# A change to a kernel

A Trainium2 kernel in Tile for eight cores. Each change is traced through the code before it is run; then its result is given, and at the end why.

## The inputs

From the reference program:

~~~python
kernel_name = 'mk_macaron_d1_jaxref_r8_de7a00'
~~~

The reference program's inputs, by name, type and shape, before any split over the cores:

~~~text
L0_attn_x: bfloat16 [8, 256, 128]
L0_attn_w_q: bfloat16 [128, 128]
L0_attn_w_k: bfloat16 [128, 128]
L0_attn_w_v: bfloat16 [128, 128]
L0_attn_w_o: bfloat16 [128, 128]
L0_ffn_Wg: bfloat16 [128, 8]
L0_ffn_bg: bfloat16 [8]
L0_ffn_W1: bfloat16 [8, 128, 512]
L0_ffn_b1: bfloat16 [8, 512]
L0_ffn_W2: bfloat16 [8, 512, 128]
L0_ffn_b2: bfloat16 [8, 128]
L0_ffn_gamma: bfloat16 [128]
L0_ffn_beta: bfloat16 [128]
~~~

## The kernel

This version passes the check below.

~~~python
from contextlib import ExitStack
import ml_dtypes
import numpy as np
import concourse.bass as bass
import concourse.tile as tile
from concourse import mybir
F32 = mybir.dt.float32
BF16 = mybir.dt.bfloat16
ALU = mybir.AluOpType
ACTF = mybir.ActivationFunctionType
EPS = 1e-5
LOOK = 0.7
LIM = {"ph": 3, "pa": 3, "py": 3, "p2": 2}
LAT = {
    ("PE", "DVE"): 200, ("PE", "ACT"): 200, ("PE", "PE"): 70,
    ("DVE", "DVE"): 127, ("DVE", "PE"): 284, ("DVE", "ACT"): 130, ("DVE", "PL"): 155,
    ("ACT", "PE"): 280, ("ACT", "DVE"): 142, ("ACT", "ACT"): 130, ("ACT", "PL"): 155,
    ("PL", "DVE"): 75, ("PL", "PE"): 220, ("PL", "ACT"): 110, ("PL", "PL"): 75,
}
def clock(t):
    return 1.63 if t < 4950 else 0.81 if t < 8365 else 1.0
class Op:
    def __init__(self, eng, dur, fn, deps, at, bias, alloc, idx):
        self.on = eng if isinstance(eng, dict) else {eng: dur}
        self.eng = next(iter(self.on))
        self.dur = self.on[self.eng]
        self.fn, self.deps, self.at, self.bias, self.alloc, self.idx = fn, deps, at, bias, alloc, idx
        self.succ, self.users, self.rank, self.end = [], [], 0.0, None
class Sched:
    def __init__(self):
        self.ops, self.wr, self.rd = [], {}, {}
        self.bias = 0
    def add(self, eng, dur, fn, r=(), w=(), at=0, alloc=None, after=(), bias=None, lag=0):
        deps = set(after)
        for k in r:
            deps.add(self.wr[k])
        for k in w:
            if k in self.wr:
                deps.add(self.wr[k])
            deps.update(self.rd.get(k, ()))
        op = Op(eng, dur, fn, deps, at, self.bias if bias is None else bias, alloc, len(self.ops))
        op.lag = lag
        for d in deps:
            d.succ.append(op)
        for k in r:
            self.rd.setdefault(k, []).append(op)
            self.wr[k].users.append(op)
        for k in w:
            self.wr[k] = op
            self.rd[k] = []
        self.ops.append(op)
        return op
    def emit(self, plan, filler=None):
        for op, e, b in plan:
            self.bank = b
            if op is None:
                filler(b)
            elif len(op.on) > 1:
                op.fn(e)
            else:
                op.fn()
    def plan(self, filler, fill_from=0):
        for op in reversed(self.ops):
            op.rank = op.dur + max([s.rank + LAT[op.eng, s.eng] for s in op.succ], default=0)
        free = {e: 0.0 for e in ("PE", "DVE", "ACT", "PL")}
        todo = sorted(self.ops, key=lambda o: -(o.rank + o.bias))
        banks = [None] * 8
        def released(b):
            o = banks[b]
            if o is None:
                return 0.0
            us = [o] + o.users
            if any(u.end is None for u in us):
                return None
            return max(o.end, *[u.end + (180 if u.eng != "PE" else 0) for u in us])
        t = 0.0
        plan = []
        while todo:
            started = False
            nxt = []
            for e in ("DVE", "ACT", "PL", "PE"):
                if free[e] > t:
                    nxt.append(free[e])
                    continue
                soon = []
                for op in todo:
                    if e not in op.on:
                        continue
                    if any(d.end is None for d in op.deps):
                        continue
                    rdy = max([op.at] + [d.end + LAT[d.eng, e] + op.lag for d in op.deps])
                    if op.alloc:
                        rel = [released(b) for b in range(8)]
                        live = {banks[b] for b, r in enumerate(rel) if r is None}
                        if sum(o.alloc == op.alloc for o in live) >= LIM[op.alloc]:
                            continue
                        if op.alloc == "p2":
                            free_b = [(max(rel[b], rel[b + 1]), b) for b in (0, 2, 4, 6)
                                      if rel[b] is not None and rel[b + 1] is not None]
                        else:
                            free_b = [(r, b) for b, r in enumerate(rel) if r is not None]
                        if not free_b:
                            continue
                        r0, b0 = min(free_b)
                        rdy = max(rdy, r0)
                    if rdy > t:
                        nxt.append(rdy)
                        soon.append((rdy, op.rank + op.bias))
                        continue
                    if e == "PL" and any(r < t + LOOK * op.on[e] and p > op.rank + op.bias + 1000 for r, p in soon):
                        continue
                    if op.alloc:
                        banks[b0] = op
                        if op.alloc == "p2":
                            banks[b0 + 1] = op
                    op.eng, op.dur = e, op.on[e]
                    plan.append((op, e, b0 if op.alloc else None))
                    op.end = t + op.dur * (clock(t) if e == "PE" else 1.0)
                    free[e] = op.end
                    nxt.append(op.end)
                    todo.remove(op)
                    started = True
                    break
                else:
                    if e == "PE" and filler and t >= fill_from:
                        ok = [b for b in range(8) if (released(b) is not None and released(b) <= t)]
                        if not ok:
                            continue
                        plan.append((None, e, min(ok, key=released)))
                        free[e] = t + 66 * clock(t)
                        nxt.append(free[e])
            t = min(x for x in nxt if x > t)
            assert t < 2e5, [(o.eng, o.idx, o.alloc, [d.idx for d in o.deps if d.end is None]) for o in todo[:40]]
        return plan
def input_shard_spec():
    return {"L0_attn_x": (("core_a", "core_b", "hbm"), None, None)}
def _rope_table():
    ang = np.array([1.0, 10.0, 100.0, 1000.0], dtype=np.float32)
    th = (np.arange(256, dtype=np.float32)[None, :] * ang[:, None]).astype(np.float64)
    c, s = np.cos(th), np.sin(th)
    out = np.zeros((128, 2, 256), dtype=np.float32)
    for p in range(128):
        i = (p % 8) // 2
        out[p, 0] = c[i]
        out[p, 1] = -s[i] if p % 2 == 0 else s[i]
    out = out.reshape(128, 2, 2, 128).transpose(0, 2, 1, 3)
    return np.ascontiguousarray(out).reshape(128, 512)
def _masks():
    m = np.zeros((128, 4, 128), dtype=np.float32)
    for p in range(128):
        m[p, (p % 32) // 8] = 1.0
    return m.reshape(128, 512).astype(ml_dtypes.bfloat16)
def _eyes():
    c = np.zeros((128, 3, 128), dtype=np.float32)
    c[:, 0] = np.eye(128)
    c[:, 1] = np.eye(128)
    c[127, 1, :] -= 1.0
    c[:, 2] = np.eye(128) - 1.0 / 128.0
    return c.reshape(128, 384).astype(ml_dtypes.bfloat16)
def kernel(tc, ins, outs):
    nc = tc.nc
    out = outs[0]
    v, s, g, pe = nc.vector, nc.scalar, nc.gpsimd, nc.tensor
    ET = mybir.EngineType
    rope_d = nc.inline_tensor(_rope_table(), name="rope_tab")
    mask_d = nc.inline_tensor(_masks(), name="head_masks")
    eye_d = nc.inline_tensor(_eyes(), name="eyes")
    with ExitStack() as st:
        cp = st.enter_context(tc.sbuf_pool(name="const", bufs=1))
        wp = st.enter_context(tc.sbuf_pool(name="work", bufs=1))
        pp = st.enter_context(tc.psum_pool(name="psum", bufs=1))
        st.enter_context(tc.manual_schedule(engines={ET.PE, ET.DVE, ET.Activation, ET.Pool, ET.SP}))
        W1, W2 = ins["L0_ffn_W1"], ins["L0_ffn_W2"]
        x_sb = cp.tile([128, 2, 128], BF16, name="x_sb")
        w1_sb = cp.tile([128, 8, 512], BF16, name="w1_sb")
        w1r = cp.tile([128, 2, 512], BF16, name="w1r")
        w1p = cp.tile([128, 8, 512], BF16, name="w1p")
        w2_sb = cp.tile([128, 8, 4, 128], BF16, name="w2_sb")
        wg_bf = cp.tile([128, 8], BF16, name="wg_bf")
        bg_bf = cp.tile([128, 8], BF16, name="bg_bf")
        b2_sb = cp.tile([8, 128], BF16, name="b2_sb")
        pad = cp.tile([128, 3, 128], BF16, name="pad")
        b1z = cp.tile([128, 2, 512], BF16, name="b1z")
        ones = cp.tile([128, 128], BF16, name="ones")
        gam = cp.tile([128, 128], BF16, name="gam")
        bet = cp.tile([128, 128], BF16, name="bet")
        rope = cp.tile([128, 2, 2, 128], F32, name="rope")
        msk = cp.tile([128, 4, 128], BF16, name="msk")
        eyes = cp.tile([128, 3, 128], BF16, name="eyes_sb")
        idb, mm, cen = eyes[:, 0, :], eyes[:, 1, :], eyes[:, 2, :]
        id32 = cp.tile([128, 128], F32, name="id32")
        idp = cp.tile([128, 128], BF16, name="idp")
        wraw = cp.tile([128, 4, 128], BF16, name="wraw")
        S = Sched()
        again = False
        def A(*args, **kw):
            return S.add(*args, **kw)
        def load1(e0, e1):
            nc.sync.dma_start(out=w1_sb[:, e0:e1, :], in_=W1[e0:e1].rearrange("e p h -> p e h"))
        def load2(e0, e1):
            nc.sync.dma_start(out=w2_sb[:, e0:e1], in_=W2[e0:e1].rearrange("e (p j) d -> p e j d", j=4))
        nc.sync.dma_start(out=x_sb[:], in_=ins["L0_attn_x"][0].rearrange("(t p) d -> p t d", t=2))
        nc.sync.dma_start(out=eyes[:], in_=eye_d[:, :].rearrange("p (a b) -> p a b", a=3))
        load1(0, 1)
        load1(1, 3)
        nc.sync.dma_start(out=w1p[127:128, :, :], in_=ins["L0_ffn_b1"][:, :].unsqueeze(0))
        load1(3, 5)
        g.memset(b1z[:], 0.0)
        g.memset(ones[:], 1.0)
        nc.sync.dma_start(out=b1z[0:1, :, :], in_=ins["L0_ffn_b1"][6:8, :].unsqueeze(0))
        nc.sync.dma_start(out=wg_bf[:], in_=ins["L0_ffn_Wg"][:, :])
        nc.sync.dma_start(out=bg_bf[:], in_=ins["L0_ffn_bg"][:].unsqueeze(0).broadcast_to((128, 8)))
        load2(0, 2)
        load1(5, 8)
        nc.sync.dma_start(out=w1r[:], in_=W1[6:8, 127, :].unsqueeze(0).broadcast_to((128, 2, 512)))
        load2(2, 5)
        load2(5, 8)
        nc.sync.dma_start(out=b2_sb[:], in_=ins["L0_ffn_b2"][:, :])
        nc.sync.dma_start(out=gam[:], in_=ins["L0_ffn_gamma"][:].unsqueeze(0).broadcast_to((128, 128)))
        nc.sync.dma_start(out=bet[:], in_=ins["L0_ffn_beta"][:].unsqueeze(0).broadcast_to((128, 128)))
        for i, n in enumerate("qkvo"):
            nc.sync.dma_start(out=wraw[:, i, :], in_=ins[f"L0_attn_w_{n}"][:, :])
        nc.sync.dma_start(out=rope[:], in_=rope_d[:, :].rearrange("p (t a c) -> p t a c", t=2, a=2))
        nc.sync.dma_start(out=msk[:], in_=mask_d[:, :].rearrange("p (a b) -> p a b", a=4))
        AT = dict(x=2130, eyes=2500, w1_0=3100, w1_1=3900, w1_3=4700, wg=4800, bg=4850, w2_0=5700, w1_5=6900, w1r=7700,
                  w2_2=8900, w2_5=10100, b2=10150, gam=10300, bet=10500, wq=10700, wk=10900, wv=11100, wo=11300, rope=12700,
                  msk=13100)
        mhalf = cp.tile([128, 1], F32, name="mhalf")
        eps = cp.tile([128, 1], F32, name="eps")
        zero = cp.tile([128, 512], BF16, name="zero")
        wg32 = cp.tile([128, 8], F32, name="wg32")
        hg = cp.tile([128, 128], F32, name="hg")
        hb = cp.tile([128, 128], F32, name="hb")
        wT = cp.tile([128, 6, 128], BF16, name="wT")
        va = cp.tile([128, 2, 16, 9], BF16, name="va")
        pT = cp.tile([128, 2, 2, 16, 128], BF16, name="pT")
        fin = [cp.tile([128, 128], BF16, name=f"fin{t}") for t in range(2)]
        ok = cp.tile([128, 32], BF16, name="ok")
        okn = cp.tile([1, 1], F32, name="okn")
        okall = cp.tile([1, 8, 1], F32, name="okall")
        oka = cp.tile([1, 1], F32, name="oka")
        oki = cp.tile([1, 1], mybir.dt.int32, name="oki")
        xnT, rkx, x1, x3 = {}, {}, {}, {}
        for t in range(2):
            rkx[t] = cp.tile([128, 4, 128], BF16, name=f"rkx{t}")
            x1[t] = wp.tile([128, 128], F32, name=f"x1_{t}")
            x3[t] = wp.tile([128, 128], F32, name=f"x3_{t}")
            for k in (1, 2):
                xnT[k, t] = cp.tile([128, 128], BF16, name=f"xnT{k}{t}")
        s.preload_act_table(ACTF.Gelu)
        v.memzero(zero[:])
        g.memset(mhalf[:], -0.5)
        g.memset(eps[:], EPS)
        A("DVE", 280, lambda: None, w=["zero"], bias=1e6)
        A("PL", 900, lambda: None, w=["b1z"], bias=1e6)
        A("PL", 30, lambda: None, w=["mhalf"], bias=1e6)
        A("ACT", 1283, lambda: None, w=["tab"], bias=1e6)
        for k, t in ((1, 0), (1, 1)):
            A("DVE", 141, lambda k=k, t=t: v.memset(xnT[k, t][96:128, :], 1.0), w=[f"xnT{k}{t}"], bias=1e5)
        for t in range(2):
            A("PL", 600, lambda t=t: g.memset(rkx[t][:], 0.0), w=[f"rkx{t}"])
        A("PL", 300, lambda: g.memset(va[:], 1.0), w=["va0", "va1"])
        for t in range(2):
            A("PL", 141, lambda t=t: g.memset(xnT[2, t][96:128, :], 1.0), w=[f"xnT2{t}"])
        A("PL", 230, lambda: g.tensor_copy(out=id32[:], in_=idb), w=["id32"], at=AT["eyes"], bias=1e5)
        ia, ib = (t_.rearrange("p (a b) -> p a b", b=2) for t_ in (idp[:], idb))
        A("PL", 250, lambda: g.tensor_copy(out=ia[:, :, 0], in_=ib[:, :, 1]), w=["idp0"], at=AT["eyes"])
        A("PL", 250, lambda: g.tensor_copy(out=ia[:, :, 1], in_=ib[:, :, 0]), w=["idp1"], at=AT["eyes"])
        A("PL", 130, lambda: g.tensor_copy(out=wg32[:], in_=wg_bf[:]), w=["wg32"], at=AT["wg"])
        A("PL", 470, lambda: g.tensor_scalar(out=hg[:], in0=gam[:], scalar1=0.5, scalar2=None, op0=ALU.mult), w=["hg"],
          at=AT["gam"])
        A("PL", 470, lambda: g.tensor_scalar(out=hb[:], in0=bet[:], scalar1=0.5, scalar2=None, op0=ALU.mult), w=["hb"],
          at=AT["bet"])
        bank = [pp.tile([128, 512], F32, name=f"bank{b}") for b in range(8)]
        def filler(b):
            pe.matmul(bank[b][:, 0:128], zero[:, 0:128], zero[:, 0:128], start=True, stop=True)
        T = {}
        U = {"PL": 0}
        def W(shape, dt, nm):
            if not (again and nm in T):
                T[nm] = wp.tile(shape, dt, name=nm)
            return T[nm]
        def P(shape, nm):
            n = int(np.prod(shape[1:]))
            ap = bank[S.bank][0:shape[0], 0:n]
            if len(shape) == 3:
                ap = ap.rearrange("p (a b) -> p a b", b=shape[2])
            elif len(shape) == 4:
                ap = ap.rearrange("p (a b c) -> p a b c", b=shape[2], c=shape[3])
            T[nm] = ap
            return ap
        EV = {"DVE": 198, "ACT": 158}
        def TT(e):
            return (v if e == "DVE" else g).tensor_tensor
        EV2 = {"DVE": 330, "ACT": 265}
        def ev(out, in_):
            def f(e):
                o, i = out(), in_()
                s.copy(out=o, in_=i) if e == "ACT" else v.tensor_copy(out=o, in_=i)
            return f
        def stats(src, key, nm, at=0):
            def f1():
                v.bn_stats(out=W([128, 6], F32, f"st{nm}")[:], in_=src)
            A("DVE", 202, f1, r=key, w=[f"st{nm}"], at=at)
            A("DVE", 75, lambda: v.bn_aggr(out=W([128, 2], F32, f"mv{nm}")[:], in_=T[f"st{nm}"][:]),
              r=[f"st{nm}"], w=[f"mv{nm}"])
            A("DVE", 69, lambda: v.tensor_scalar(out=W([128, 1], F32, f"ve{nm}")[:], in0=T[f"mv{nm}"][:, 1:2], scalar1=EPS,
                                                 scalar2=None, op0=ALU.add), r=[f"mv{nm}"], w=[f"ve{nm}"])
            A("PL", 505, lambda: g.tensor_tensor(out=W([128, 1], F32, f"r{nm}")[:], in0=T[f"ve{nm}"][:], in1=mhalf[:],
                                                 op=ALU.pow), r=[f"ve{nm}", "mhalf"], w=[f"r{nm}"])
        def ffn_in(k, t, xin, key, at=0):
            n = f"{k}{t}"
            stats(xin, key, "f" + n, at)
            A("DVE", 256, lambda: v.tensor_scalar(out=W([128, 128], F32, "xn" + n)[:], in0=xin,
                                                  scalar1=T["mvf" + n][:, 0:1], scalar2=T["rf" + n][:],
                                                  op0=ALU.subtract, op1=ALU.mult),
              r=["mvf" + n, "rf" + n, *key], w=["xn" + n])
            A("PE", 130, lambda: pe.transpose(P([128, 128], "xT" + n)[:], T["xn" + n][:], id32[:]),
              r=["xn" + n, "id32"], w=["xT" + n], alloc="pa")
            A("DVE", 198, lambda: v.tensor_copy(out=xnT[k, t][0:127, :], in_=T["xT" + n][0:127]), r=["xT" + n],
              w=["xnT" + n])
            A("ACT", 158, lambda: s.copy(out=W([128, 128], F32, "x32" + n)[:], in_=T["xT" + n][:]), r=["xT" + n],
              w=["x32" + n], after=[S.wr["xnT" + n]])
            if (k, t) == (1, 0):
                A("PL", 300, lambda: g.tensor_copy(out=W([128, 128], BF16, "xnF" + n)[:], in_=T["x32" + n][:]),
                  r=["x32" + n], w=["xnF" + n])
            A("PE", 30, lambda: pe.matmul(P([128, 8], "lp" + n)[:], T["x32" + n][:], wg32[:], start=True,
                                          stop=True), r=["x32" + n, "wg32"], w=["lp" + n], alloc="pa")
            A("DVE", 77, lambda: v.tensor_tensor(out=W([128, 8], F32, "lg" + n)[:], in0=T["lp" + n][:], in1=bg_bf[:],
                                                 op=ALU.add), r=["lp" + n], w=["lg" + n], at=AT["bg"])
            A("DVE", 77, lambda: v.max(out=W([128, 8], F32, "mx" + n)[:], in_=T["lg" + n][:]), r=["lg" + n], w=["mx" + n])
            A("DVE", 130, lambda: v.tensor_scalar(out=W([128, 1], F32, "nb" + n)[:], in0=T["mx" + n][:, 0:1],
                                                  scalar1=T["mx" + n][:, 1:2], scalar2=-0.5, op0=ALU.add, op1=ALU.mult),
              r=["mx" + n], w=["nb" + n])
            A("DVE", 130, lambda: v.tensor_scalar(out=W([128, 8], F32, "mk" + n)[:], in0=T["lg" + n][:],
                                                  scalar1=T["mx" + n][:, 1:2], scalar2=0.5, op0=ALU.is_ge, op1=ALU.mult),
              r=["mx" + n, "lg" + n], w=["mk" + n])
            A("ACT", 193, lambda: s.activation(out=W([128, 8], F32, "th" + n)[:], in_=T["lg" + n][:], func=ACTF.Tanh,
                                               bias=T["nb" + n][:], scale=1.0), r=["nb" + n, "lg" + n], w=["th" + n])
            A("DVE", 77, lambda: v.scalar_tensor_tensor(out=W([128, 8], F32, "cb" + n)[:], in0=T["th" + n][:], scalar=1.0,
                                                        in1=T["mk" + n][:], op0=ALU.add, op1=ALU.mult),
              r=["th" + n, "mk" + n], w=["cb" + n])
            A("DVE", 77, lambda: v.scalar_tensor_tensor(out=pad[:, t, 0:8], in0=T["th" + n][:], scalar=1.0,
                                                        in1=T["mk" + n][:], op0=ALU.add, op1=ALU.mult),
              r=["th" + n, "mk" + n, "pad"], w=["cp" + n])
            A("PE", 66, lambda: pe.matmul(P([128, 128], "cT" + n)[:], pad[:, t, :], idb, start=True, stop=True),
              r=["cp" + n], w=["cT" + n], alloc="pa")
            A(EV, 0, ev(lambda: W([128, 128], BF16, "cTb" + n)[:], lambda: T["cT" + n][:]), r=["cT" + n],
              w=["cTb" + n])
            A("PL", 470, lambda: g.tensor_tensor(out=W([128, 128], F32, "xb" + n)[:], in0=xin, in1=hb[:], op=ALU.add),
              r=["hb", *key], w=["xb" + n])
            A("PE", 66, lambda: pe.matmul(P([128, 128], "bp" + n)[:], T["cTb" + n][:], pad[:, 2, :], start=True,
                                          stop=True), r=["cTb" + n, "b2p"], w=["bp" + n], alloc="pa")
        def ffn_mid(k, t):
            n = f"{k}{t}"
            for e in range(8):
                m = f"{n}_{e}"
                raw = (k, t) == (1, 0) and e >= 6
                def up(e=e, m=m, raw=raw):
                    hp = P([128, 4, 128], "hp" + m)
                    for j in range(4):
                        if raw:
                            pe.matmul(hp[:, j, :], w1_sb[:, e, j::4], T["xnF" + n][:], start=True, stop=False)
                            pe.matmul(hp[:, j, :], b1z[:, e - 6, j::4], ones[:], start=False, stop=True)
                        else:
                            pe.matmul(hp[:, j, :], w1p[:, e, j::4], xnT[k, t][:], start=True, stop=True)
                def down(e=e, m=m):
                    yp = P([128, 128], "yp" + m)
                    for j in range(4):
                        pe.matmul(yp[:], T["gl" + m][:, j, :], w2_sb[:, e, j, :], start=(j == 0), stop=(j == 3))
                def gate(e=e, m=m):
                    a = T["acc" + n] if e else W([128, 128], F32, "acc" + n)
                    in1 = a if e else T["xn" + n]
                    v.scalar_tensor_tensor(out=a[:], in0=T["yp" + m][:], scalar=T["cb" + n][:, e:e + 1], in1=in1[:],
                                           op0=ALU.mult, op1=ALU.add)
                A("PE", 528 if raw else 264, up, r=["xnF" + n, "b1z"] if raw else ["xnT" + n, f"w1p{e}"], w=["hp" + m],
                  alloc="ph", at=AT["w1_5"] if raw else 0)
                A("ACT", 478, lambda m=m: s.activation(out=W([128, 4, 128], BF16, "gl" + m)[:], in_=T["hp" + m][:],
                                                       func=ACTF.Gelu), r=["hp" + m, "tab"], w=["gl" + m])
                A("PE", 264, down, r=["gl" + m], after=[S.wr[f"yp{n}_{e - 1}"]] if e else [], w=["yp" + m], alloc="py", bias=S.bias + 2500, at=AT["w2_0" if e < 2 else "w2_2" if e < 5 else "w2_5"])
                A("DVE", 263, gate, r=["yp" + m, "cb" + n] + (["acc" + n] if e else ["xn" + n]), w=["acc" + n])
                if e == 4:
                    A("DVE", 200, lambda: v.tensor_tensor(out=T["acc" + n][:], in0=T["bp" + n][:], in1=T["acc" + n][:],
                                                          op=ALU.add), r=["bp" + n, "acc" + n], w=["acc" + n])
        def ffn_out(k, t, dst, dkey):
            n = f"{k}{t}"
            A("DVE", 1, lambda: None, r=["acc" + n], w=["accf" + n])
            stats_late("acc" + n, "g" + n)
            A("DVE", 263, lambda: v.scalar_tensor_tensor(out=W([128, 128], F32, "u" + n)[:], in0=T["acc" + n][:],
                                                         scalar=T["mvg" + n][:, 0:1], in1=hg[:], op0=ALU.subtract,
                                                         op1=ALU.mult), r=["acc" + n, "mvg" + n, "hg"], w=["u" + n])
            if k == 1:
                A("PL", 574, lambda: g.tensor_scalar(out=W([128, 128], F32, "ur" + n)[:], in0=T["u" + n][:],
                                                     scalar1=T["rg" + n][:], scalar2=None, op0=ALU.mult),
                  r=["u" + n, "rg" + n], w=["ur" + n], bias=-5000)
                A("PL", 410, lambda: g.tensor_tensor(out=dst, in0=T["ur" + n][:], in1=T["xb" + n][:], op=ALU.add),
                  r=["ur" + n, "xb" + n], w=[dkey], bias=-5000)
            else:
                A("DVE", 263, lambda: v.scalar_tensor_tensor(out=dst, in0=T["u" + n][:], scalar=T["rg" + n][:],
                                                             in1=T["xb" + n][:], op0=ALU.mult, op1=ALU.add),
                  r=["u" + n, "rg" + n, "xb" + n], w=[dkey])
        def stats_late(tn, nm):
            A("DVE", 202, lambda: v.bn_stats(out=W([128, 6], F32, f"st{nm}")[:], in_=T[tn][:]), r=[tn], w=[f"st{nm}"])
            A("DVE", 75, lambda: v.bn_aggr(out=W([128, 2], F32, f"mv{nm}")[:], in_=T[f"st{nm}"][:]),
              r=[f"st{nm}"], w=[f"mv{nm}"])
            if nm == "g21":
                late = [S.wr[k] for k in S.wr if k.startswith(("gl2", "th2"))]
                tab3 = A("ACT", 1283, lambda: s.preload_act_table(ACTF.Sqrt), after=late, w=["tab3"], bias=1e5)
                A("ACT", 200, lambda: s.activation(out=W([128, 1], F32, f"sd{nm}")[:], in_=T[f"mv{nm}"][:, 1:2],
                                                   func=ACTF.Sqrt, bias=eps[:], scale=1.0), r=[f"mv{nm}", "mhalf"],
                  w=[f"sd{nm}"], after=[tab3])
                A("DVE", 70, lambda: v.reciprocal(out=W([128, 1], F32, f"r{nm}")[:], in_=T[f"sd{nm}"][:]), r=[f"sd{nm}"],
                  w=[f"r{nm}"])
                return
            A("DVE", 69, lambda: v.tensor_scalar(out=W([128, 1], F32, f"ve{nm}")[:], in0=T[f"mv{nm}"][:, 1:2], scalar1=EPS,
                                                 scalar2=None, op0=ALU.add), r=[f"mv{nm}"], w=[f"ve{nm}"])
            if nm[0] == "a":
                A("PL", 505, lambda: g.tensor_tensor(out=W([128, 1], BF16, f"b{nm}")[:], in0=T[f"ve{nm}"][:], in1=mhalf[:],
                                                     op=ALU.pow), r=[f"ve{nm}", "mhalf"], w=[f"b{nm}"])
            A("PL", 505, lambda: g.tensor_tensor(out=W([128, 1], F32, f"r{nm}")[:], in0=T[f"ve{nm}"][:], in1=mhalf[:],
                                                 op=ALU.pow), r=[f"ve{nm}", "mhalf"], w=[f"r{nm}"])
        BT = (6000, 0)
        def prep(e):
            at = AT["w1_0" if e < 1 else "w1_1" if e < 3 else "w1_3" if e < 5 else "w1_5"]
            if e >= 6:
                for c in range(4):
                    cs = slice(128 * c, 128 * c + 128)
                    A("PL", 420, lambda cs=cs: g.tensor_tensor(out=w1p[0:127, e, cs], in0=w1_sb[0:127, e, cs],
                                                               in1=w1r[0:127, e - 6, cs], op=ALU.subtract),
                      w=[f"w1p{e}"], at=AT["w1r"], bias=BT[0] - 20000 + 500 * (6 - e))
                return
            A("PE", 264, lambda: pe.matmul(P([128, 512], f"wp{e}")[:], mm, w1_sb[:, e, :], start=True, stop=True),
              w=[f"wp{e}"], at=max(at, AT["eyes"]), alloc="ph")
            A({"ACT": 478, "DVE": 598}, 0, ev(lambda: w1p[0:127, e, :], lambda: T[f"wp{e}"][0:127]), r=[f"wp{e}"],
              w=[f"w1p{e}"])
        def wtr():
            def tr(ns, nm):
                ps = P([128, len(ns), 128], nm)
                for i, n in enumerate(ns):
                    pe.matmul(ps[:, i, :], wraw[:, "qkvo".index(n.lower()), :], idb if n.islower() else idp[:], start=True,
                              stop=True)
            def centre(nm, n):
                ps = P([128, n, 128], "c" + nm)
                pe.matmul(ps, cen, T[nm + "s"][:], start=True, stop=True)
            EV3 = {"DVE": 465, "ACT": 372}
            A("PE", 132, lambda: tr("kK", "wtk"), r=["idp0", "idp1"], w=["wtk"], at=AT["wk"], alloc="pa")
            A(EV2, 0, ev(lambda: W([128, 2, 128], BF16, "wtks")[:], lambda: T["wtk"]), r=["wtk"], w=["wtks"])
            A("PE", 132, lambda: centre("wtk", 2), r=["wtks"], w=["cwtk"], alloc="pa")
            A(EV2, 0, ev(lambda: wT[:, 0:2, :], lambda: T["cwtk"]), r=["cwtk"], w=["wTk"])
            A("PE", 264, lambda: tr("qQvo", "wtq"), r=["idp0", "idp1"], w=["wtq"], at=AT["wo"], alloc="pa")
            A(EV3, 0, ev(lambda: W([128, 3, 128], BF16, "wtqs")[:], lambda: T["wtq"][:, 0:3, :]), r=["wtq"], w=["wtqs"])
            A(EV, 0, ev(lambda: wT[:, 5, :], lambda: T["wtq"][:, 3, :]), r=["wtq"], w=["wTo"], after=[S.wr["wtqs"]])
            A("PE", 198, lambda: centre("wtq", 3), r=["wtqs"], w=["cwtq"], alloc="pa")
            A(EV3, 0, ev(lambda: wT[:, 2:5, :], lambda: T["cwtq"]), r=["cwtq"], w=["wTq"])
        RS8 = float(1.0 / np.sqrt(8.0))
        def at_pre(t):
            n = f"1{t}"
            m = f"c{t}"
            A("DVE", 202, lambda: v.bn_stats(out=W([128, 6], F32, f"st{m}")[:], in_=T["xb" + n][:]), r=["xb" + n],
              w=[f"st{m}"])
            A("DVE", 75, lambda: v.bn_aggr(out=W([128, 2], F32, f"mv{m}")[:], in_=T[f"st{m}"][:]), r=[f"st{m}"],
              w=[f"mv{m}"])
            A("PL", 574, lambda: g.tensor_scalar(out=W([128, 128], F32, "xc" + n)[:], in0=T["xb" + n][:],
                                                 scalar1=T[f"mv{m}"][:, 0:1], scalar2=None, op0=ALU.subtract),
              r=["xb" + n, f"mv{m}"], w=["xc" + n])
        def at_in(t):
            n = f"{t}"
            A("DVE", 263, lambda: v.scalar_tensor_tensor(out=W([128, 128], BF16, "xw" + n)[:], in0=T["u1" + n][:],
                                                         scalar=T["rg1" + n][:], in1=T["xc1" + n][:], op0=ALU.mult,
                                                         op1=ALU.add), r=["u1" + n, "rg1" + n, "xc1" + n], w=["xw" + n])
            A("PE", 66, lambda: pe.matmul(P([128, 128], "xwp" + n), T["xw" + n][:], idb, start=True, stop=True),
              r=["xw" + n], w=["xwp" + n], alloc="pa")
            A(EV, 0, ev(lambda: W([128, 128], BF16, "xwT" + n)[:], lambda: T["xwp" + n]), r=["xwp" + n], w=["xwT" + n])
            def rotated(a, sl, wk):
                def proj():
                    ps = P([128, 2, 128], "pp" + a + n)
                    for i in range(2):
                        pe.matmul(ps[:, i, :], wT[:, sl + i, :], T["xwT" + n][:], start=True, stop=True)
                A("PE", 132, proj, r=["xwT" + n, wk], w=["pp" + a + n], alloc="pa")
                A("DVE", 335, lambda: v.tensor_tensor(out=W([128, 2, 128], BF16, "pr" + a + n)[:], in0=T["pp" + a + n],
                                                      in1=rope[:, t], op=ALU.mult), r=["pp" + a + n], w=["pr" + a + n],
                  at=AT["rope"])
                A("DVE", 135, lambda: v.tensor_tensor(out=W([128, 128], BF16, "r" + a + n)[:], in0=T["pr" + a + n][:, 0, :],
                                                      in1=T["pr" + a + n][:, 1, :], op=ALU.add), r=["pr" + a + n],
                  w=["r" + a + n])
            rotated("k", 0, "wTk")
            rotated("q", 2, "wTq")
            A("PE", 66, lambda: pe.matmul(P([128, 128], "vp" + n), T["xwT" + n][:], wT[:, 4, :], start=True,
                                          stop=True), r=["xwT" + n, "wTq"], w=["vp" + n], alloc="pa")
            stats_late("xw" + n, "a" + n)
            A("PE", 66, lambda: pe.matmul(P([128, 128], "row" + n), T["ba" + n][:].broadcast_to((128, 128)), idb,
                                          start=True, stop=True), r=["ba" + n], w=["row" + n], alloc="pa")
            A(EV, 0, ev(lambda: W([128, 128], BF16, "rw" + n)[:], lambda: T["row" + n]), r=["row" + n],
              w=["rw" + n])
            def values(e):
                o, i = va[:, t, :, 0:8], T["vp" + n].rearrange("p (h d) -> p h d", d=8)
                if e == "ACT":
                    s.activation(out=o, in_=i, func=ACTF.Copy, scale=T["ra" + n][:])
                else:
                    v.tensor_scalar(out=o, in0=i, scalar1=T["ra" + n][:], scalar2=None, op0=ALU.mult)
            A({"DVE": 198, "ACT": 251}, 0, values, r=["vp" + n, "ra" + n], w=["va" + n])
            for j in range(4):
                sl = slice(32 * j, 32 * j + 32)
                A({"DVE": 135, "PL": 260}, 0, lambda e, j=j, sl=sl: TT(e)(out=rkx[t][sl, j, :], in0=T["rw" + n][sl, :],
                                                                     in1=T["rk" + n][sl, :], op=ALU.mult),
                  r=["rw" + n, "rk" + n, f"rkx{t}"], w=[f"rkx{t}_{j}"])
            A({"DVE": 135, "PL": 260}, 0, lambda e: TT(e)(out=W([128, 128], BF16, "rs" + n)[:], in0=T["rw" + n][:],
                                                          in1=T["rq" + n][:], op=ALU.mult), r=["rw" + n, "rq" + n],
              w=["rs" + n])
            A("DVE", 335, lambda: v.tensor_tensor(out=W([128, 4, 128], BF16, "qx" + n)[:],
                                                  in0=T["rs" + n][:].unsqueeze(1).broadcast_to((128, 4, 128)), in1=msk[:],
                                                  op=ALU.mult), r=["rs" + n], w=["qx" + n], at=AT["msk"])
        def score(qt, kt, j, tab):
            m = f"{qt}{kt}{j}"
            A("PE", 264, lambda: pe.matmul(P([128, 512], "sp" + m), rkx[kt][:, j, :], T[f"qx{qt}"][:], start=True,
                                           stop=True), r=[f"qx{qt}", f"rkx{kt}_{j}"], w=["sp" + m], alloc="ph")
            return A("ACT", 478, lambda: s.activation(out=pT[:, qt, kt, 4 * j:4 * j + 4, :], in_=T["sp" + m],
                                                      func=ACTF.Exp, scale=RS8), r=["sp" + m], w=["pT" + m], after=[tab])
        def at_out(qt):
            n = f"{qt}"
            for j in range(4):
                def pv(j=j):
                    if j == 0:
                        P([128, 16, 9], "pv" + n)
                    for h in range(4 * j, 4 * j + 4):
                        for kt in range(2):
                            pe.matmul(T["pv" + n][:, h, :], pT[:, qt, kt, h, :], va[:, kt, h, :], start=(kt == 0),
                                      stop=(kt == 1))
                prev = [f"pv{n}_{j - 1}"] if j else []
                A("PE", 200, pv, r=[f"pT{qt}0{j}", f"pT{qt}1{j}", "va0", "va1"] + prev, w=[f"pv{n}_{j}"],
                  alloc=None if j else "py")
            pvk = [f"pv{n}_{j}" for j in range(4)]
            A("DVE", 165, lambda: v.reciprocal(out=W([128, 16, 1], F32, "rc" + n)[:], in_=T["pv" + n][:, :, 8:9]), r=pvk,
              w=["rc" + n])
            A("DVE", 200, lambda: v.tensor_tensor(out=W([128, 16, 8], BF16, "yn" + n)[:], in0=T["pv" + n][:, :, 0:8],
                                                  in1=T["rc" + n][:].broadcast_to((128, 16, 8)), op=ALU.mult),
              r=pvk + ["rc" + n], w=["yn" + n])
            if not again:
                A("PL", 100, lambda: g.tensor_scalar(out=W([128, 16], BF16, "oka" + n)[:], in0=T["rc" + n][:, :, 0],
                                                     scalar1=1e-30, scalar2=None, op0=ALU.is_ge), r=["rc" + n],
                  w=["oka" + n], bias=-1e4)
                A("PL", 100, lambda: g.tensor_scalar(out=W([128, 16], BF16, "okb" + n)[:], in0=T["rc" + n][:, :, 0],
                                                     scalar1=1e25, scalar2=None, op0=ALU.is_le), r=["rc" + n],
                  w=["okb" + n], bias=-1e4)
                A("PL", 100, lambda: g.tensor_tensor(out=ok[:, 16 * qt:16 * qt + 16], in0=T["oka" + n][:],
                                                     in1=T["okb" + n][:], op=ALU.mult), r=["oka" + n, "okb" + n],
                  w=["ok" + n], bias=-1e4)
            A("PE", 66, lambda: pe.matmul(P([128, 128], "yT" + n)[:], T["yn" + n][:].rearrange("p h d -> p (h d)"), idb,
                                          start=True, stop=True), r=["yn" + n], w=["yT" + n],
              alloc="pa")
            A(EV, 0, ev(lambda: W([128, 128], BF16, "ys" + n)[:], lambda: T["yT" + n]), r=["yT" + n],
              w=["ys" + n])
            A("PE", 66, lambda: pe.matmul(P([128, 128], "op" + n)[:], T["ys" + n][:], wT[:, 5, :], start=True,
                                          stop=True), r=["ys" + n, "wTo"], w=["op" + n], alloc="pa")
            A("DVE", 200, lambda: v.tensor_tensor(out=x3[qt][:], in0=T["op" + n][:], in1=x1[qt][:], op=ALU.add),
              r=["op" + n, "x1" + n], w=["x3" + n])
        S.bias = BT[0]
        A("DVE", 165, lambda: v.memset(pad[:], 0.0), w=["pad"])
        A({"DVE": 95, "PL": 150}, 0, lambda e: (v if e == "DVE" else g).tensor_copy(out=pad[0:8, 2, :], in_=b2_sb[:]),
          r=["pad"], w=["b2p"], at=AT["b2"])
        for e in range(8):
            prep(e)
        for t in range(2):
            S.bias = BT[0] + 1000 - t
            A("DVE", 1, lambda: None, w=[f"x0{t}"], at=AT["x"])
            ffn_in(1, t, x_sb[:, t, :], [f"x0{t}"])
        S.bias = 0
        S.bias = 1e4
        wtr()
        S.bias = 0
        for t in range(2):
            S.bias = BT[t]
            ffn_mid(1, t)
            S.bias = 1e4
            at_pre(t)
            S.bias = (4000, 0)[t]
            ffn_out(1, t, x1[t][:], f"x1{t}")
            at_in(t)
        S.bias = 0
        gelus = [S.wr[f"gl1{t}_{e}"] for t in range(2) for e in range(8)]
        tab1 = A("ACT", 1283, lambda: s.preload_act_table(ACTF.Exp), after=gelus, w=["tab1"], bias=1e5)
        exps = []
        BQ = (1500, 0)
        for qt in range(2):
            S.bias = BQ[qt]
            for kt in range(2):
                for j in range(4):
                    exps.append(score(qt, kt, j, tab1))
        for qt in range(2):
            S.bias = BQ[qt]
            at_out(qt)
        A("ACT", 1283, lambda: s.preload_act_table(ACTF.Gelu), after=exps, w=["tab"], bias=1e5)
        for t in range(2):
            S.bias = (2000, 0)[t]
            ffn_in(2, t, x3[t][:], [f"x3{t}"])
            ffn_mid(2, t)
            ffn_out(2, t, fin[t][:], f"fin{t}")
        PIECES = ((0, 0, 128), (1, 0, 64), (1, 64, 64))
        every = [cp.tile([n // 2, 8, 256], BF16, name=f"every{i}") for i, (_, _, n) in enumerate(PIECES)]
        cc = open_cc = None
        def enter():
            nonlocal cc, open_cc
            open_cc = ExitStack()
            cc = open_cc.enter_context(tc.collective(replica_groups=[list(range(8))], sems=len(PIECES) + 1,
                                                     shared_outs=[x[:] for x in every] + [okall[:]]))
        def send(t):
            for i, (tt, p, n) in enumerate(PIECES):
                if tt == t:
                    inc = cc.remote_dma_broadcast_einops(every[i][:], fin[t][p:p + n, :], remote_sem=cc.sems[i],
                                                         repeat="R (a b) f -> S a R (b f)", sizes=dict(b=2))
                    cc.wait_inc(cc.sems[i], inc, acquire=[every[i][:]])
                    (nc.sync, nc.scalar)[i % 2].dma_start(
                        out=out[:, 128 * t + p:128 * t + p + n, :].rearrange("r (a b) f -> a r (b f)", b=2),
                        in_=every[i][:])
        for t in range(2):
            A("PL", 30, lambda t=t: send(t), r=[f"fin{t}"], w=[f"sent{t}"])
        A("PE", 30, lambda: pe.matmul(P([128, 32], "okp"), ones[:], ok[:], start=True, stop=True),
          r=["ok0", "ok1", "b1z"], w=["okp"], alloc="pa", bias=-2e4)
        A("DVE", 80, lambda: v.tensor_reduce(out=okn[:], in_=T["okp"][0:1], axis=mybir.AxisListType.X, op=ALU.add), r=["okp"],
          w=["okn"], bias=-2e4)
        A("PL", 1000, enter, w=["cc"], after=[S.wr["rc1"]], bias=-3e4)
        def tell():
            inc = cc.remote_dma_broadcast_einops(okall[:], okn[:], remote_sem=cc.sems[-1], repeat="R p f -> S p R f")
            cc.wait_inc(cc.sems[-1], inc, acquire=[okall[:]])
        A("PL", 30, tell, r=["okn", "cc"], w=["told"], bias=-3e4)
        A("DVE", 80, lambda: v.tensor_reduce(out=oka[:], in_=okall[:], axis=mybir.AxisListType.XY, op=ALU.add), r=["told"],
          w=["oka"], bias=-3e4, lag=1500)
        A("DVE", 80, lambda: v.tensor_copy(out=oki[:], in_=oka[:]), r=["oka"], w=["oki"], bias=-3e4)
        plan = S.plan(True, fill_from=300)
        end = max(i for i, (op, e, _) in enumerate(plan) if e == "PE" and op is not None)
        S.emit([x for i, x in enumerate(plan) if x[0] is not None or i < end], filler)
        open_cc.close()
        def true_max():
            tab1 = A("ACT", 1283, lambda: s.preload_act_table(ACTF.Exp), w=["tab1"], bias=1e5)
            for qt in range(2):
                for h in range(16):
                    j, m = h // 4, f"m{qt}_{h}"
                    def sc(qt=qt, h=h, j=j, m=m):
                        ps = P([128, 2, 128], "s" + m)
                        for kt in range(2):
                            pe.matmul(ps[:, kt, :], T[f"qx{qt}"][:, h % 4, :], rkx[kt][:, j, :], start=True, stop=True)
                    A("PE", 132, sc, w=["s" + m], alloc="ph")
                    A("DVE", 330, lambda m=m: v.tensor_reduce(out=W([128, 1], F32, "mx" + m)[:], in_=T["s" + m],
                                                              axis=mybir.AxisListType.XY, op=ALU.max), r=["s" + m],
                      w=["mx" + m])
                    A("DVE", 70, lambda m=m: v.tensor_scalar(out=W([128, 1], F32, "nm" + m)[:], in0=T["mx" + m][:],
                                                             scalar1=-RS8, scalar2=None, op0=ALU.mult), r=["mx" + m],
                      w=["nm" + m])
                    A("ACT", 400, lambda m=m: s.activation(out=W([128, 2, 128], BF16, "e" + m[:2] + m[-1])[:],
                                                           in_=T["s" + m], func=ACTF.Exp, bias=T["nm" + m][:], scale=RS8),
                      r=["s" + m, "nm" + m], w=["e" + m[:2] + m[-1]], after=[tab1])
                    def tp(m=m):
                        ps = P([128, 2, 128], "t" + m)
                        for kt in range(2):
                            pe.matmul(ps[:, kt, :], T["e" + m[:2] + m[-1]][:, kt, :], idb, start=True, stop=True)
                    A("PE", 132, tp, r=["e" + m[:2] + m[-1]], w=["t" + m], alloc="pa")
                    A("DVE", 330, lambda m=m, qt=qt, h=h: v.tensor_copy(out=pT[:, qt, :, h, :], in_=T["t" + m]),
                      r=["t" + m], w=[f"pTm{qt}{h}"])
                for j in range(4):
                    for kt in range(2):
                        A("DVE", 1, lambda: None, r=[f"pTm{qt}{h}" for h in range(4 * j, 4 * j + 4)], w=[f"pT{qt}{kt}{j}"])
            exps = [S.wr[f"pT{qt}{kt}{j}"] for qt in range(2) for kt in range(2) for j in range(4)]
            for nm in ("va0", "va1", "wTo", "x10", "x11"):
                A("DVE", 1, lambda: None, w=[nm])
            for qt in range(2):
                at_out(qt)
            A("ACT", 1283, lambda: s.preload_act_table(ACTF.Gelu), after=exps, w=["tab"], bias=1e5)
            for nm in ("hg", "hb", "id32", "wg32", "mhalf", "pad", "b2p"):
                A("DVE", 1, lambda: None, w=[nm])
            for t in range(2):
                A("DVE", 1, lambda: None, w=[f"xnT2{t}"])
            for e in range(8):
                A("DVE", 1, lambda: None, w=[f"w1p{e}"])
            for t in range(2):
                ffn_in(2, t, x3[t][:], [f"x3{t}"])
                ffn_mid(2, t)
                ffn_out(2, t, fin[t][:], f"fin{t}")
            S.emit(S.plan(False))
        count = nc.values_load(oki[:], min_val=0, max_val=8 * 4096,
                               skip_runtime_bounds_check_because="it counts 32768 flags, each 0 or 1")
        with tc.If(count < 8 * 4096):
            S, again = Sched(), True
            AT = dict.fromkeys(AT, 0)
            true_max()
            enter()
            for t in range(2):
                send(t)
            open_cc.close()
~~~

## The check

Each version is built for the chip and then run in the instruction-level simulator with its race detector on. The run must end, and the outputs must be finite and agree with the reference within bounds. A version can fail by a data race, a semaphore race, a deadlock, NaN or inf, wrong values, a read of memory that it has not written, or a refusal by the build. The simulator fills memory that was never written with NaN and refuses most reads of bytes that still belong to an earlier tile. Tile gives a tile its slot at its first write; tiles of one tag take their slots in the order in which the code first writes them, while other ready work may be reordered; a deadlock over slots is found when the kernel is built.

## Change 1, to the kernel above

~~~diff
--- before.py
+++ after.py
@@ -304,10 +304,9 @@
             A("DVE", 202, f1, r=key, w=[f"st{nm}"], at=at)
             A("DVE", 75, lambda: v.bn_aggr(out=W([128, 2], F32, f"mv{nm}")[:], in_=T[f"st{nm}"][:]),
               r=[f"st{nm}"], w=[f"mv{nm}"])
-            A("DVE", 69, lambda: v.tensor_scalar(out=W([128, 1], F32, f"ve{nm}")[:], in0=T[f"mv{nm}"][:, 1:2], scalar1=EPS,
-                                                 scalar2=None, op0=ALU.add), r=[f"mv{nm}"], w=[f"ve{nm}"])
-            A("PL", 505, lambda: g.tensor_tensor(out=W([128, 1], F32, f"r{nm}")[:], in0=T[f"ve{nm}"][:], in1=mhalf[:],
-                                                 op=ALU.pow), r=[f"ve{nm}", "mhalf"], w=[f"r{nm}"])
+            A("PL", 505, lambda: g.tensor_scalar(out=W([128, 1], F32, f"r{nm}")[:], in0=T[f"mv{nm}"][:, 1:2],
+                                                        scalar1=EPS, scalar2=-0.5, op0=ALU.add, op1=ALU.pow),
+              r=[f"mv{nm}", "mhalf"], w=[f"r{nm}"])
         def ffn_in(k, t, xin, key, at=0):
             n = f"{k}{t}"
             stats(xin, key, "f" + n, at)
~~~

### Trace

1. The diff has one hunk, inside `stats`. It deletes the DVE op that writes tile `ve{nm}` from `mv{nm}[:, 1:2]` plus `EPS`, and the Pool `tensor_tensor` pow that reads `ve{nm}` and `mhalf`. It adds one Pool `tensor_scalar` that reads `mv{nm}[:, 1:2]`, with `scalar1=EPS`, `scalar2=-0.5`, `op0=ALU.add`, `op1=ALU.pow`, into `r{nm}`. The Sched keys become `r=[f"mv{nm}", "mhalf"]`, `w=[f"r{nm}"]`. No PSUM bank, tag or semaphore is named.

2. Who calls it? Only `ffn_in`, through `stats(xin, key, "f" + n, at)`, so `nm` is f10, f11, f20, f21. `stats_late` has its own `ve` lines for names beginning with g and a, and they stay. The deleted tiles are therefore `vef10` to `vef21`. Does any other line read them? `ffn_in` reads `T["mvf" + n]` and `T["rf" + n]` only. No lookup of a missing `T` entry arises.

3. First trip, nm = f10. `v.bn_stats` writes a [128, 6] tile and `v.bn_aggr` writes `mvf10`, [128, 2] fp32. The new op reads column 1, a [128, 1] operand starting 4 bytes into the row, aligned for fp32, and the same column the old add read. `W([128, 1], F32, "rf10")` is created and fully written. All 128 partitions match. Column 1 is the variance, as in the old line, so the value is (var + 1e-5)^-0.5.

4. Is the operand legal for Pool? Input and output come from `wp`, an `sbuf_pool`; the Trainium skill forbids Pool only PSUM, and `mv` is not there. The kernel already issues `g.tensor_scalar` with immediates (`hg`, `okan`-type tests) and with pointer scalars (`ur`). It already issues `ALU.pow` on Pool as a `tensor_tensor`. The new pairing is pow as the second op of a two-op `tensor_scalar`. The Trainium skill does not say which ALU ops that form takes on Pool. No printed line refuses it, so this remains the one unsettled point.

5. Ordering. Formerly DVE wrote `ve` and Pool waited for it; now Pool waits for `bn_aggr`. The Sched edge comes from `r=[f"mv{nm}"]`, so `bn_aggr` is emitted before the Pool op, and Tile adds the DVE-to-Pool wait from the tile accesses. The following `xn` op reads both `mvf` and `rf`; its keys list both, so Pool to DVE is also ordered. Two readers of `mvf` do not conflict. On DVE, the removed op's neighbours `bn_aggr` and the next chosen op have no need of `ve`.

6. Does the unused key `"mhalf"` break `add`? `self.wr["mhalf"]` is set by `A("PL", 30, ..., w=["mhalf"])` before `ffn_in`, and in `true_max` by the loop over `("hg", "hb", "id32", "wg32", "mhalf", ...)`. The key only adds an edge. The tile is still read by `stats_late`.

7. The plan shifts: the chain loses 69 + 155 + 127 and gains 155, about 196 ns per FFN input. Can a new order break something unkeyed? `send` uses `cc` without reading the key "cc"; `enter` becomes ready after `rc1`. `fin0` needs its attention output, `ffn_in(2, 0)`, eight gelus of 478 and the output norm, several thousand ns on a chain starting from `x30`. The bias of `enter` is -3e4, so it takes an idle slot on Pool; query 0's chain may run ahead of query 1's, yet all exps precede the Gelu table load that FFN 2 needs. The eight gelus then leave far more than 196 ns of slack.

8. Banks: does a shifted plan reuse a bank too early? `released` demands that each user has an end, so the emission order puts users before the next owner, and Tile derives waits from the bank tiles. Timing estimates affect speed only. Middle trip f20 and last f21 follow the same lines.

9. The `again` path: `W` returns existing `T["rff"...]`-style names, namely `rf20` and `rf21`, already allocated. The new op rewrites them after `bn_aggr` rewrites `mvf20`. Its consumers are keyed.

10. Weighing: values, waits and written bytes agree with the old code, and space falls by 4 small tiles. The riskiest access is the Pool read of `mv{nm}[:, 1:2]`, closed by `r=[f"mv{nm}", "mhalf"]` and Tile's own dependency. The residual risk is a build refusal of pow inside the Pool `tensor_scalar`. The forecast is a pass.

Verdict before the run: it passes the check (chance of passing: 77 in 100).

### Result

The version was refused by the build.

~~~text
AssertionError: tensor_scalar on nc.gpsimd: op0=add and op1=pow must each be one of bypass, add, subtract, mult, max, min, is_equal, is_gt, is_ge, is_le, is_lt, the Pool engine's TENSOR_SCALAR op set (neuron-cc: NCC_IXCG966 "Instruction engine check failed (Pool)"; a bit-vector op pair is a Vector-engine-only form there, NCC_IBIR766). not_equal and the bit-vector ops run on nc.vector.tensor_scalar; divide, pow, mod and abs_max on neither engine's tensor_scalar
~~~

## Trying a fix

Step 4 names this fault: the message's op0=add and op1=pow are `ALU.add` and `ALU.pow` of the new Pool `tensor_scalar` in `stats`. Neither engine's `tensor_scalar` takes pow. Pow must return to the accepted `tensor_tensor` with `mhalf`, while the EPS add can stay on Pool.

~~~diff
--- before.py
+++ after.py
@@ -305,7 +305,8 @@
             A("DVE", 75, lambda: v.bn_aggr(out=W([128, 2], F32, f"mv{nm}")[:], in_=T[f"st{nm}"][:]),
               r=[f"st{nm}"], w=[f"mv{nm}"])
-            A("PL", 505, lambda: g.tensor_scalar(out=W([128, 1], F32, f"r{nm}")[:], in0=T[f"mv{nm}"][:, 1:2],
-                                                        scalar1=EPS, scalar2=-0.5, op0=ALU.add, op1=ALU.pow),
-              r=[f"mv{nm}", "mhalf"], w=[f"r{nm}"])
+            A("PL", 100, lambda: g.tensor_scalar(out=W([128, 1], F32, f"ve{nm}")[:], in0=T[f"mv{nm}"][:, 1:2],
+                                                 scalar1=EPS, scalar2=None, op0=ALU.add), r=[f"mv{nm}"], w=[f"ve{nm}"])
+            A("PL", 505, lambda: g.tensor_tensor(out=W([128, 1], F32, f"r{nm}")[:], in0=T[f"ve{nm}"][:], in1=mhalf[:],
+                                                 op=ALU.pow), r=[f"ve{nm}", "mhalf"], w=[f"r{nm}"])
         def ffn_in(k, t, xin, key, at=0):
             n = f"{k}{t}"
~~~

Add is in the message's Pool set, and the pow instruction is the one that the passing kernel issues. The `ve` key orders the two Pool ops, and Tile derives the wait from the tile. The four 4-byte tiles return, so space equals the passing kernel's. The remaining risk is the shifted plan: `send` has no `cc` key, yet it follows eight gelus and the output norm, which leaves ample slack. A pass is expected. Chance of passing: 93 in 100.

The patched version passed the check.

The run confirms that the build takes the Pool add followed by the Pool `tensor_tensor` pow, and that the check passes; the patched version was not run on a chip. The patch cures the fault. It gives up the fusion and keeps tile `ve{nm}`, but the add stays off DVE. "Pow must return" is too strong: for `g21`, `stats_late` uses `Sqrt` and a DVE reciprocal. No other printed `tensor_scalar` uses pow.

## Why change 1 failed

The message states the deciding rule: what an engine accepts is fixed per instruction form, so both ops of a Pool `tensor_scalar` have to be in that form's own set. The assertion rises while the kernel is being built, when `S.emit` calls the lambda. Before the change these lines were protected by the split: the add ran apart on DVE, and the power was raised in another form, with `mhalf` as the second tensor.

On a chip. The build refuses this version, so no program exists and nothing reaches a chip.

The trace in hindsight. Step 4 went wrong. It met the right spot, calling "pow as the second op of a two-op `tensor_scalar`" the "one unsettled point", then let it pass because "No printed line refuses it". It took as support that Pool already ran `tensor_scalar` and already ran pow, although these were two different instruction forms.

The printed code held a hint, not proof: every rsqrt on Pool goes through `tensor_tensor` with a tile `mhalf` filled with -0.5, and a separate DVE add comes first, while the Pool `tensor_scalar` calls use only `mult`, `subtract`, `is_ge` and `is_le`. The op list itself is in the message.

Step 10 repeated the doubt as a residual risk yet forecast a pass. Step 8's "Timing estimates affect speed only" holds for the banks but not for the plan as a whole: `send` uses `cc` without a key, so its place after `enter` rests on the estimates. Step 9's `T["rff"...]` is a slip for `rf20` and `rf21`. The estimate in step 7, 69 + 127 = 196 ns net, agrees with the planner's printed numbers for the refused version. The patched version has the add back in the chain, as a Pool op entered at 100.

To carry over. When a change moves an ALU op into another instruction form or onto another engine, check every op of the new instruction against the op set of that form on that engine: `ALU.pow` being accepted in `tensor_tensor` says nothing about `tensor_scalar`.
